# A change to a kernel

A Trainium2 kernel in raw Bass. Each change is traced through the code before it is run; then its result is given, and at the end why.

## The inputs

From the reference program:

~~~python
kernel_name = 'mk_adj_ffn_d1_adj_r2_1a37ab'
_drawn_inputs = setup_inputs
def setup_inputs(seed: int=0):
    np.random.seed(seed)
    _w = jnp.asarray
    def _rec_inputs():
        import jax
        import jax.numpy as jnp
        _gk = jax.random.key(seed)
        x = -0.0002422 + 1 * jax.random.normal(jax.random.fold_in(_gk, 1), (128, 128, 128), jnp.float32)
        _a = jax.random.bernoulli(jax.random.fold_in(_gk, 2), 0.125, (128, 128, 128))
        _a = jnp.logical_or(_a, jnp.swapaxes(_a, -1, -2))
        _a = jnp.logical_or(_a, jnp.eye(128, dtype=bool))
        adj = _a.astype(jnp.int32)
        return (x, adj)
    x, adj = _rec_inputs()
    def _L0_gnn_setup():
        import jax, jax.numpy as jnp
        import numpy as np
        NEG_INF = -9000000000000000.0
        LEAKY_SLOPE = 0.2
        key = jax.random.key(seed)
        k1, k2, k3, k4, k5, k6 = jax.random.split(key, 6)
        B, N, D = (256, 200, 128)
        hidden = jax.random.normal(k1, (B, N, D), dtype=jnp.float32)
        adj = jax.random.randint(k2, (B, N, N), 0, 5, dtype=jnp.int32)
        a0 = jax.random.normal(k3, (D,), dtype=jnp.float32)
        a1 = jax.random.normal(k4, (D,), dtype=jnp.float32)
        a2 = jax.random.normal(k5, (D,), dtype=jnp.float32)
        a3 = jax.random.normal(k6, (D,), dtype=jnp.float32)
        return {'hidden': hidden, 'adj': adj, 'a0': a0, 'a1': a1, 'a2': a2, 'a3': a3}
    _L0_gnn_all = _L0_gnn_setup()
    _L0_gnn_in = {k: v for k, v in _L0_gnn_all.items() if k in ('a0', 'a1', 'a2', 'a3')}
    del _L0_gnn_all
    def _L0_ffn_setup():
        import jax, jax.numpy as jnp
        import numpy as np
        D_MODEL = 128
        N_EXPERTS = 16
        HIDDEN = 256
        SCALE = 0.02
        key = jax.random.key(seed)
        ks = jax.random.split(key, 5)
        x = jax.random.normal(ks[0], (4, 4096, D_MODEL), dtype=jnp.float32)
        gate_w = jax.random.normal(ks[1], (D_MODEL, N_EXPERTS), dtype=jnp.float32) * SCALE
        gate_b = jnp.zeros((N_EXPERTS,), dtype=jnp.float32)
        w1 = jax.random.normal(ks[2], (N_EXPERTS, D_MODEL, HIDDEN), dtype=jnp.float32) * SCALE
        w2 = jax.random.normal(ks[3], (N_EXPERTS, D_MODEL, HIDDEN), dtype=jnp.float32) * SCALE
        w3 = jax.random.normal(ks[4], (N_EXPERTS, HIDDEN, D_MODEL), dtype=jnp.float32) * SCALE
        return {'x': x, 'gate_w': gate_w, 'gate_b': gate_b, 'w1': w1, 'w2': w2, 'w3': w3}
    _L0_ffn_all = _L0_ffn_setup()
    _L0_ffn_in = {k: v for k, v in _L0_ffn_all.items() if k in ('gate_w', 'gate_b', 'w1', 'w2', 'w3')}
    del _L0_ffn_all
    return {'x': x, 'adj': adj, 'L0_gnn_a0': _L0_gnn_in['a0'], 'L0_gnn_a1': _L0_gnn_in['a1'], 'L0_gnn_a2': _L0_gnn_in['a2'], 'L0_gnn_a3': _L0_gnn_in['a3'], 'L0_ffn_gate_w': _L0_ffn_in['gate_w'], 'L0_ffn_gate_b': _L0_ffn_in['gate_b'], 'L0_ffn_w1': _L0_ffn_in['w1'], 'L0_ffn_w2': _L0_ffn_in['w2'], 'L0_ffn_w3': _L0_ffn_in['w3']}
def setup_inputs(seed=0):
    import zlib
    import numpy as np
    out = dict(_drawn_inputs(seed))
    spreads = {'L0_ffn_gate_b': (0.0, 0.8)}
    factors = {'L0_ffn_gate_w': 8.0, 'L0_ffn_w1': 8.0, 'L0_ffn_w2': 8.0, 'L0_ffn_w3': 8.0}
    for name, (base, spread) in spreads.items():
        noise = np.random.default_rng([zlib.crc32(name.encode()), seed]).standard_normal(out[name].shape)
        drawn = base * np.exp(spread * noise) if base else spread * noise
        out[name] = jnp.asarray(drawn.astype(out[name].dtype))
    for name, factor in factors.items():
        out[name] = (out[name] * factor).astype(out[name].dtype)
    return out
~~~

## The kernel

This version passes the check below. Parts that the changes do not touch are left out, as marked.

~~~python
import concourse.bass as bass
from concourse import mybir
from contextlib import ExitStack
def gnn_then_moe(nc: bass.Bass, x, adj, a0, a1, a2, a3, gate_w, gate_b, w1, w2, w3, out):
    f32, bf16, i32, u32, u16 = (mybir.dt.float32, mybir.dt.bfloat16, mybir.dt.int32, mybir.dt.uint32,
                                mybir.dt.uint16)
    ALU, ACT, AX = mybir.AluOpType, mybir.ActivationFunctionType, mybir.AxisListType.X
    ds = bass.ds
    P = 128
    B, N, D = x.shape
    E, _, H = w1.shape
    K = 4
    T = 4
    G = B // T
    C = T * D
    TOP = 2
    EPS = 1e-5
    SLOPE = 0.2
    ROOT = 2.0 ** 28
    SQUARES = 2
    TOKENS = B * N
    HC = H // P
    ROW = D + 6
    ROW2 = ROW + D
    RSTD, SHIFT, G0, SLOT1, G1, DEST = range(D, ROW)
    GATE = [G0, G1]
    W2 = 2 * P
    EW = 2 * H + HC * D
    UNIT = 1024
    AREA = 18 * UNIT
    IDLE = AREA - 3 * W2
    ROWS = E // 2 * AREA
    UP = 2 * H
    S = 12
    SURE = (TOKENS - E * (W2 - 1)) // W2
    PAIRS = TOKENS // W2 - SURE
    TILES = SURE + E // 2 + PAIRS
    TURNS_EACH = TILES // S
    BITS = 18
    MARK = 1 << BITS
    NOWHERE = 1 << 26
    EARLY = G - 6
    EARLY_TURNS = (EARLY * T * P - E * (W2 - 1)) // W2 // S
    LAST = 5
    def spread(a, b):
        n, k = len(a) + len(b), len(a)
        return [a[(i + 1) * k // n - 1] if (i + 1) * k // n > i * k // n else b[i - i * k // n] for i in range(n)]
# ... lines 48 to 50 left out
    first = EARLY_TURNS * S
    TILE = wholes[:first] + spread(mixed[:-LAST], spread(lones, wholes[first:])) + mixed[-LAST:]
    COPIES = [sum({"whole": 1, "lone": 0, "mixed": 2}[TILE[i][0]] for i in range(j % S, j + 1, S))
              for j in range(TILES)]
    HB, SB, XQ = 4, 6, 6
    T2 = 2 * T
    first_list = nc.dram_tensor("first_list", (ROWS, ROW), f32, kind="Internal").ap()
    second_list = nc.dram_tensor("second_list", (ROWS, ROW2), f32, kind="Internal").ap()
    x_v = x.rearrange("b n d -> n b d")
    adj_v = adj.rearrange("b n m -> n b m")
    table_row = nc.dram_tensor("table_row", (P, TOP), i32, kind="Internal").ap()
    out_rows = out.rearrange("b n d -> (b n) d")
    ctx = ExitStack()
    with ctx:
        def sb(name, shape, dt=f32):
            return ctx.enter_context(nc.sbuf_tensor(name, shape, dt))
        def pb(name, shape, dt=f32):
            return ctx.enter_context(nc.psum_tensor(name, shape, dt))
        def sem(name):
            return ctx.enter_context(nc.semaphore(name))
        X = sb("X", [P, XQ, C])
# ... lines 72 to 109 left out
        before = sb("before", [P, TOP * E], bf16)
# ... lines 111 to 140 left out
        behind = sb("behind", [P, TOP, 3 * E])
# ... lines 142 to 173 left out
        padf = sb("padf", [P, TOP, E])
        pads = sb("pads", [P, TOP, E])
        padding = sb("padding", [P, 2, ROW2])
        TURNS = 4
        xin = sb("xin", [P, S, 2, ROW2])
        we = late[:, 0:S * 2 * UP].rearrange("p (u a c) -> p u a c", u=S, a=2)
        xT = sb("xT", [P, 2, W2])
        silu = sb("silu", [P, 2, HC * W2])
        hid = sb("hid", [P, 2, HC * W2])
        bank = [pb(f"bank{i}", [P, 512]) for i in range(4)]
        psS = pb("psS", [P, T, K * D])
        psT, psE, psO, psL = bank
        psG = [psS[:, 0, :], psS[:, 1, :]]
        psU = [psS[:, 2, :], psS[:, 3, :]]
        psX = [bank[0], bank[1]]
        psY = [bank[2], bank[3]]
        s_const = sem("s_const")
        s_const2 = sem("s_const2")
        s_base = sem("s_base")
        s_small = sem("s_small")
        s_x = [sem(f"s_xg{i}") for i in range(XQ)]
        s_adj = [sem(f"s_adj{i}") for i in range(2)]
        s_turn2 = sem("s_turn2")
# ... lines 197 to 261 left out
        s_xn = [sem(f"s_xn{i}") for i in range(TURNS)]
        s_xTp = [sem(f"s_xTp{i}") for i in range(TURNS)]
        s_xT = [sem(f"s_xT{i}") for i in range(TURNS)]
        s_G = [sem(f"s_G{i}") for i in range(TURNS)]
        s_U = [sem(f"s_U{i}") for i in range(TURNS)]
        s_silu = [sem(f"s_silu{i}") for i in range(TURNS)]
        s_hid = [sem(f"s_hid{i}") for i in range(TURNS)]
        s_Y = [sem(f"s_Y{i}") for i in range(TURNS)]
        s_y = [sem(f"s_y{i}") for i in range(TURNS)]
        s_z = [sem(f"s_z{i}") for i in range(S)]
        CONSTS = 12
        AT = 2 * T * E
        def stage_v(p):
            return stage[:, p, :].rearrange("p (t c) -> p t c", t=T)
        def stage_pair(j):
            return stage[:, ds(2 * j % SB, 2), :].rearrange("p a (t c) -> p (a t) c", t=T)
        def wait(eng, s, value):
            if not isinstance(value, int) or value > 0:
                eng.wait_ge(s, value)
        def wait_apart(eng, *waits):
            waits = [(s, v if isinstance(v, int) else eng.snap(v)) for s, v in waits]
            eng.wait_ge(s_const, CONSTS)
            for s, value in waits:
                wait(eng, s, value)
        LAST_LAG = 6
        def steps(body):
            for s in range(-1, G + LAST_LAG):
                body(s, lambda lag: 0 <= s - lag < G)
        def to_send(s):
            if s < G + 2:
                return range(max(s - 7, 0), max(s - 6, 0))
            return {G + 2: range(0), G + 3: range(G - 5, G - 3), G + 4: range(G - 3, G - 2)}.get(s, range(G - 2, G))
        def pair(s, lag):
            return (s - lag) // 2 if 0 < s - lag < G and (s - lag) % 2 else None
        def norms(s):
            return slice(0 if s + 1 < G else 1, 2 if 0 <= s - 4 < G else 1)
        def tiles(eng, body, ahead, r, turns=1, between=None):
            first, end = r * TILES, (r + 1) * TILES
            def fixed(j):
                body(j // S, j % S, lambda d: first <= j + d < end)
            at, last = first // S + turns, (end - 2) // S
            for j in range(first - ahead, at * S):
                fixed(j)
                if between:
                    between(j)
            with eng.Fori(at, last) as n:
                for u in range(S):
                    body(n, u, lambda d: True)
            for j in range(last * S, end + 1):
                fixed(j)
        def wait_in(eng, n, u, d):
            wait(eng, s_in[(u + d) % S], (n + (u + d) // S + 1) * 32)
        def done(eng, sems, n, u, d):
            wait(eng, sems[(u + d) % TURNS], n * (S // TURNS) + (u + d) // TURNS + 1)
        block = ctx.enter_context(nc.Block())
        @block.sync
        def _(sp):
            def load_x(g):
                wait(sp, s_x1, g - XQ + 1)
                sp.dma_start(X[:, g % XQ, :].rearrange("p (t d) -> p t d", t=T),
                             x_v[:, ds(g * T, T), :]).then_inc(s_x[g % XQ], 16)
            def load_adj(g):
                wait(sp, s_squares, g - 1)
                sp.dma_start(adjt[:, g % 2, :].rearrange("p (t d) -> p t d", t=T),
                             adj_v[:, ds(g * T, T), :]).then_inc(s_adj[g % 2], 16)
            def load_expert(e):
                sp.dma_start(wts[:, ds(e * EW, H)], w1[ds(e, 1), :, :].rearrange("e d h -> d (e h)")
                             ).then_inc(s_w, 16)
                sp.dma_start(wts[:, ds(e * EW + H, H)], w2[ds(e, 1), :, :].rearrange("e d h -> d (e h)")
                             ).then_inc(s_w, 16)
                sp.dma_start(wts[:, ds(e * EW + 2 * H, HC * D)].rearrange("p (c o) -> p c o", c=HC),
                             w3[ds(e, 1), :, :].rearrange("e (c p) o -> p (e c) o", p=P)).then_inc(s_w, 16)
# ... lines 334 to 352 left out
            def early_word(r, j):
                return sp.value_load(etable_i[0:1, ds(2 * j, 1)])
            def unit_word(r, i):
                return sp.value_load(table_i[0:1, ds(i, 1), r])
            def whole_word(r, j):
                return unit_word(r, 2 * j)
            def lone_word(r, e):
                return sp.value_load(lone_i[0:1, r, e:e + 1])
            def rows_of(word):
                return nc.s_assert_within(word & (MARK - 1), 0, ROWS - W2,
                                          skip_runtime_bounds_check_because="places lie in their area")
            def copy_weights(word, u, a):
                e = (word >> BITS) & (E - 1)
                sp.dma_start(we[:, u, a, :], wts[:, ds(e * EW, UP)]).then_inc(s_we[u], 16)
            LISTS = ((first_list, ROW), (second_list, ROW2))
            def load_rows(r, word, u, a):
                rows, width = LISTS[r]
                sp.dma_start(xin[:, u, a, 0:width], rows[ds(rows_of(word), P), :]).then_inc(s_in[u], 16)
            def load_whole(r, word, u):
                rows, width = LISTS[r]
                sp.dma_start(xin[:, u, :, 0:width],
                             rows[ds(rows_of(word), W2), :].rearrange("(k p) c -> p k c", p=P)
                             ).then_inc(s_in[u], 16)
                sp.sem_inc(s_in[u], 16)
                copy_weights(word, u, 0)
            def load_tile(r, j):
                kind, i = TILE[j]
                u = j % S
                wait(sp, s_z[u], (r * TURNS_EACH + j // S) * 32)
                if kind == "whole":
                    load_whole(r, whole_word(r, i), u)
# ... lines 384 to 390 left out
            def load_whole_turns(r, word_of):
                with sp.Fori(r * TURNS_EACH + 1, r * TURNS_EACH + EARLY_TURNS) as n:
                    for u in range(S):
                        sp.wait_ge(s_z[u], n * 32)
                        sp.sem_inc(s_turn, 1)
                        load_whole(r, word_of(r, (n - r * TURNS_EACH) * S + u), u)
# ... lines 397 to 415 left out
            for u in range(S - LAST):
                sp.wait_ge(s_z[u], TURNS_EACH * 32)
            for u in range(LAST):
                sp.wait_ge(s_z[S - LAST + u], real[u])
# ... lines 420 to 426 left out
            for u in range(S):
                sp.wait_ge(s_z[u], 2 * TURNS_EACH * 32)
        @block.gpsimd
        def _(pool):
# ... lines 431 to 438 left out
            nc.gpsimd.iota(eiota[:, :], [[1, E]], base=0, channel_multiplier=0,
                           allow_small_or_imprecise_dtypes=True).then_inc(s_const, 1)
            nc.gpsimd.iota(tileno[:, :], [[0, 1]], base=0, channel_multiplier=1,
                           allow_small_or_imprecise_dtypes=True).then_inc(s_const, 1)
            nc.gpsimd.iota(entry[:, :], [[1, 3 * E]], base=0, channel_multiplier=0,
                           allow_small_or_imprecise_dtypes=True).then_inc(s_const2, 1)
            nc.gpsimd.iota(nine[:, :], [[9, E]], base=0, channel_multiplier=0,
                           allow_small_or_imprecise_dtypes=True).then_inc(s_const2, 1)
            nc.gpsimd.iota(odd[:, :], [[0, E // 2], [1, 2]], base=0, channel_multiplier=0,
                           allow_small_or_imprecise_dtypes=True).then_inc(s_const2, 1)
            nc.gpsimd.iota(dest[:, :], [[N, B]], base=0, channel_multiplier=1).then_inc(s_const, 1)
            nc.gpsimd.iota(parity_i[:, :], [[0, 1]], base=0, channel_multiplier=1).then_inc(s_par, 1)
            nc.gpsimd.memset(unit[:, :], 0.0).then_inc(s_const2, 1)
            pool.wait_ge(s_const2, 7)
            nc.gpsimd.memset(unit[0:1, :], float(UNIT)).then_inc(s_const, 1)
            nc.gpsimd.affine_select(out=ident[:, :], in_=ident[:, :], compare_op=ALU.not_equal, fill=1.0,
# ... lines 455 to 460 left out
            def step(s, on):
                if on(5):
                    g = s - 5
                    wait(pool, s_scat[g % SB], g // SB * (T * 16))
                    pool.wait_ge(s_sh, s + 1)
                    nc.gpsimd.tensor_copy(stage_v(g % SB)[:, :, DEST].bitcast(i32), dest[:, ds(g * T, T)]
                                          ).then_inc(s_dest, 1)
                    nc.gpsimd.tensor_copy(stage_v(g % SB)[:, :, RSTD:SHIFT + 1], norm[:, (s + 1) % 2, 1, :, :]
                                          ).then_inc(s_dest, 1)
                if s < G + 4:
                    ln, b = norms(s), s % 2
                    wait(pool, s_st1, min(s + 2, G))
                    wait(pool, s_st2, s - 3)
                    nc.gpsimd.tensor_scalar(veps[:, b, ln, :], stats[:, b, ln, :, 2], 1.0 / D, EPS, ALU.mult, ALU.add
                                            ).then_inc(s_ve, 1)
                    wait(pool, s_sh, s + 1)
                    nc.gpsimd.tensor_scalar(negmean[:, ln, :], stats[:, b, ln, :, 1], -1.0, None, ALU.mult
                                            ).then_inc(s_neg, 1)
                    pool.wait_ge(s_ve, s + 2)
                    wait(pool, s_h, min(s, G))
                    wait(pool, s_scaled, s - 5)
                    wait(pool, s_dest, 2 * (s - 6) + 2)
                    nc.gpsimd.tensor_tensor(norm[:, b, ln, :, 0], veps[:, b, ln, :], minus_half[:, ln, :],
                                            ALU.pow).then_inc(s_rs, 1)
                    pool.wait_ge(s_rs, s + 2)
                    pool.wait_ge(s_neg, s + 2)
                    nc.gpsimd.tensor_tensor(norm[:, b, ln, :, 1], negmean[:, ln, :], norm[:, b, ln, :, 0], ALU.mult
                                            ).then_inc(s_sh, 1)
                if pair(s, 6) is not None:
                    j = pair(s, 6)
                    grp = stage_pair(j)
                    pool.wait_ge(s_g1, j + 1)
                    nc.gpsimd.tensor_tensor(grp[:, :, G1], e2[:, j % 2, :], grp[:, :, G0], ALU.mult
                                            ).then_inc(s_g2, 1)
                for g in to_send(s):
                    pool.wait_ge(s_dest, 2 * g + 2)
                    pool.wait_ge(s_slot, g // 2 + 1)
                    pool.wait_ge(s_g2, g // 2 + 1)
                    for t in range(T):
                        pool.indirect_dma_start(
                            first_list[:, :], bass.IndirectOffsetOnAxis(ap=slot[:, g % SB, t:t + 1], axis=0),
                            stage_v(g % SB)[:, t, :], None).then_inc(s_scat[g % SB], 16)
            steps(step)
            def first_out(n, u, on):
                if on(-1):
                    done(pool, s_y, n, u, -1)
                    pool.sem_inc(s_turn2, 1)
                    u = (u - 1) % S
                    for k in range(2):
                        pool.indirect_dma_start(
                            second_list[:, :],
                            bass.IndirectOffsetOnAxis(ap=xin[:, u, k, SLOT1:SLOT1 + 1].bitcast(i32), axis=0),
                            xin[:, u, k, :], None, bounds_check=ROWS - 1, oob_is_err=False
                        ).then_inc(s_z[u], 16)
            def second_out(n, u, on):
                if on(-1):
                    done(pool, s_y, n, u, -1)
                    pool.sem_inc(s_turn2, 1)
                    u = (u - 1) % S
                    for k in range(2):
                        pool.indirect_dma_start(
                            out_rows[:, :],
                            bass.IndirectOffsetOnAxis(ap=xin[:, u, k, DEST:DEST + 1].bitcast(i32), axis=0),
                            xin[:, u, k, 0:D], None, bounds_check=TOKENS - 1, oob_is_err=False
                        ).then_inc(s_z[u], 16)
            tiles(pool, first_out, 0, 0)
            tiles(pool, second_out, 0, 1)
            for u in range(S):
                pool.wait_ge(s_z[u], len(range(u, TOP * TILES, S)) * 32)
        @block.scalar
        def _(act):
            act.wait_ge(s_const, CONSTS)
            nc.scalar.activation(unused[:, :], minus_half[:, 0, :], ACT.Exp)
            def step(s, on):
                b = s % 2
                if pair(s, 6) is not None:
                    j = pair(s, 6)
                    act.wait_ge(s_gap, j + 1)
# ... lines 539 to 566 left out
                if on(-1):
                    g = s + 1
                    act.wait_ge(s_adj[g % 2], (g // 2 + 1) * 16)
                    wait(act, s_pen, g)
                    nc.scalar.activation(adjb, adjt[:, g % 2, :], ACT.Copy).then_inc(s_adjb, 1)
                if on(2):
                    g = s - 2
                    act.wait_ge(s_probTp, g + 1)
                    wait(act, s_O, g)
                    nc.scalar.activation(probT[:, :], psO[:, :], ACT.Copy).then_inc(s_probT, 1)
                if on(4):
                    g = s - 4
                    act.wait_ge(s_x1Tp, g + 1)
                    wait(act, s_L, g)
                    nc.scalar.activation(x1T[:, :], psE[:, :], ACT.Copy).then_inc(s_x1T, 1)
                if on(-1):
                    g = s + 1
                    act.wait_ge(s_sh, s + 2)
                    wait(act, s_O, g - HB + 1)
                    for t in range(T):
                        last = nc.scalar.activation(h[:, g % HB, t * D:(t + 1) * D], X[:, g % XQ, t * D:(t + 1) * D],
                                                    ACT.Identity, scale=norm[:, b, 0, t, 0:1],
                                                    bias=norm[:, b, 0, t, 1:2])
                    last.then_inc(s_h, 1)
            steps(step)
            def tile(n, u, on):
                w = u % 2
                if on(0):
                    done(act, s_hid, n, u, -2)
                    done(act, s_G, n, u, 0)
                    nc.scalar.activation(silu[:, w, :], psG[w], ACT.Silu).then_inc(s_silu[u % TURNS], 1)
                if on(1):
                    done(act, s_U, n, u, -1)
                    done(act, s_xTp, n, u, 1)
                    nc.scalar.activation(xT[:, 1 - w, :], psX[1 - w][:, 0:W2], ACT.Copy
                                         ).then_inc(s_xT[(u + 1) % TURNS], 1)
            def pad(r, rows, width, e):
                row = act.value_load(padrow[0:1, r, e:e + 1], min_val=0, max_val=ROWS - P)
                act.dma_start(rows[ds(row, P), :], padding[:, 0, 0:width]).then_inc(s_padded[r], 16)
            def table_and_pads(j):
                if j == 4:
                    act.wait_ge(s_pad, 2)
# ... lines 609 to 614 left out
                    act.dma_start(table_i[:, :, :], table_row[:, :].rearrange("(o p) c -> o p c", o=1)
                                  ).then_inc(s_table, 16)
                if 4 <= j < 4 + E:
                    pad(0, first_list, ROW, j - 4)
                if 4 + E <= j < 4 + 2 * E:
                    pad(1, second_list, ROW2, j - 4 - E)
            tiles(act, tile, 1, 0, 3, table_and_pads)
            tiles(act, tile, 1, 1)
        @block.vector
        def _(dve):
            v = nc.vector
            def constants():
                dve.wait_ge(s_const, CONSTS)
                for r in range(TOP):
# ... lines 629 to 632 left out
                for r in range(TOP):
                    v.tensor_tensor(base[:, r * E:(r + 1) * E], up[:, :], sign[:, r, 0, :], ALU.mult
                                    ).then_inc(s_base, 1)
                v.tensor_scalar(upr[:, :], up[:, :], float(UNIT), None, ALU.mult).then_inc(s_base, 1)
                dve.wait_ge(s_base, 6)
                for r in range(TOP):
# ... lines 639 to 647 left out
                v.tensor_scalar(mean[:, :], ident[:, :], 0.0, 1.0 / D, ALU.mult, ALU.add)
                v.tensor_scalar(minusb[:, :], ident[:, :], -1.0, None, ALU.mult).then_inc(s_base, 1)
            def places():
                dve.wait_ge(s_par, 1)
                dve.wait_ge(s_base, 9)
                link(v.tensor_scalar(parity_i[:, :], parity_i[:, :], 1, W2.bit_length() - 1, ALU.bitwise_and,
                                     ALU.logical_shift_left))
                v.tensor_scalar(swap[:, :], parity_i[:, :], -float(W2), None, ALU.add)
                link(v.scalar_tensor_tensor(nine[:, :], eiota[:, :], float(MARK), upr[:, :], ALU.mult, ALU.add))
                for r in range(TOP):
                    for a in (0, 1):
                        v.scalar_tensor_tensor(place[:, r, a, :], odd[:, :], swap[:, 0:1], nine[:, :], ALU.mult, ALU.add)
                    last = v.scalar_tensor_tensor(place[:, r, 2, :], odd[:, :], -float(P), nine[:, :], ALU.mult, ALU.add)
                link(last)
            links = [0]
            def link(ins):
                links[0] += 1
                ins.then_inc(s_mid, 1)
                dve.wait_ge(s_mid, links[0])
            def two_stats(b, ln, t, rows):
                return v.bn_stats(stats[:, b, ln, t:t + 2, :].rearrange("p t c -> p (t c)"), rows)
            def early_list():
# ... lines 670 to 686 left out
            def step(s, on):
# ... lines 688 to 700 left out
                if on(-1):
                    g = s + 1
                    dve.wait_ge(s_x[g % XQ], (g // XQ + 1) * 16)
                    wait(dve, s_sh, s)
                    for t in range(0, T, 2):
# ... lines 706 to 721 left out
                if on(2):
                    g, p = s - 2, s % 2
                    dve.wait_ge(s_leaky, g + 1)
                    v.tensor_reduce(negmax[:, p, :], prob[:, p, :].rearrange("p (t d) -> p t d", t=T),
                                    AX, ALU.max, negate=True).then_inc(s_nm, 1)
                if on(5):
                    g = s - 5
# ... lines 729 to 732 left out
                if pair(s, 6) is not None:
                    j = pair(s, 6)
                    q, grp = j % 2, stage_pair(j)
                    dve.wait_ge(s_e2, j + 1)
                    v.tensor_scalar(den[:, :], e2[:, q, :], 1.0, None, ALU.add).then_inc(s_den, 1)
                    dve.wait_ge(s_cum, j + 1)
                    dve.wait_ge(s_L, min(s - 4, G))
# ... lines 740 to 748 left out
                    with nc.allow_low_precision(reason="whole numbers under 2 ** 24"):
                        v.tensor_reduce(grp[:, :, SLOT1].bitcast(i32), hit[:, :, E:2 * E], AX, ALU.add,
                                        apply_absolute_value=True)
                        v.tensor_reduce(slot[:, ds(2 * j % SB, 2), :].rearrange("p a t -> p (a t)"),
                                        hit[:, :, 0:E], AX, ALU.add, apply_absolute_value=True).then_inc(s_slot, 1)
                if on(3):
                    g, q = s - 3, (s - 3) % 2
# ... lines 756 to 818 left out
            v.tensor_copy(count_i[:, :, :], total).then_inc(s_counted, 1)
            def lists(j):
                every = [P, TOP, 3 * E]
                first = (slice(None), slice(None), 0, slice(None))
                whole, unit_bits = W2.bit_length() - 1, P.bit_length() - 1
                if j == -2:
                    dve.wait_ge(s_counted, 1)
                    v.tensor_tensor(pads[:, :, :], count[:, :, :], sign[first], ALU.mult)
                    v.tensor_scalar(units_i[:, :, :], count_i[:, :, :], unit_bits, None, ALU.arith_shift_right)
                    v.tensor_scalar(half_i[:, :, :], count_i[:, :, :], unit_bits, 1, ALU.arith_shift_right,
                                    ALU.bitwise_and)
                    link(v.tensor_scalar(full_i[:, :, :], count_i[:, :, :], whole, 1, ALU.arith_shift_right,
                                         ALU.logical_shift_left))
                if j == -1:
                    v.tensor_copy(seq[:, :, 2 * E:3 * E], half_i[:, :, :])
                    v.tensor_tensor(seq[:, :, E:2 * E], full_i[:, :, :], early[:, :, :], ALU.subtract)
                    v.tensor_copy(skip[:, :, 2 * E:3 * E], full_i[:, :, :])
                    v.scalar_tensor_tensor(steps_f[:, :, :], units_i[:, :, :], float(P), sign[first], ALU.mult, ALU.mult)
                    link(v.tensor_tensor(padf[:, :, :], pads[:, :, :], fstart[:, :, :], ALU.add))
                if j == 0:
                    v.tensor_tensor(lone_i[:, :, :], steps_f[:, :, :], place[:, :, 2, :], ALU.add).then_inc(s_lone, 1)
                    for r in range(TOP):
                        last = v.tensor_tensor_scan(upto[:, r, :], seq[:, r, :], zeroE[:, :], 0.0, ALU.add, ALU.add)
                    link(last)
                if j == 1:
                    v.tensor_scalar(left[:, :], eiota[0:1, 0:S], -2.0, upto[0:1, 0, 3 * E - 1:3 * E],
                                    ALU.mult, ALU.add)
                    v.tensor_scalar(past[:, :, :], upto[:, :, :], tileno[:, 0:1], None, ALU.is_le)
                    link(v.tensor_tensor(behind[:, :, :], upto[:, :, :], seq[:, :, :], ALU.subtract))
                if j == 2:
                    v.tensor_copy(padrow[:, :, :], padf[:, :, :]).then_inc(s_padrow, 1)
                    v.tensor_scalar(left_f[:, :], left[:, :], 2 * (SURE + PAIRS) - 2 * (S - 1) - 1.5, 32.0, ALU.is_gt,
                                    ALU.mult)
                    v.tensor_reduce(which[:, :], past[:, :, :], AX, ALU.add)
                    link(v.tensor_scalar(within[:, :, :], behind[:, :, :], -1.0, tileno[:, 0:1], ALU.mult, ALU.add))
                if j == 3:
                    v.tensor_scalar(real_i[:, :], left_f[:, :], float((TURNS_EACH - 1) * 32), None, ALU.add
                                    ).then_inc(s_real, 1)
                    v.tensor_scalar(idle[:, :], which[:, :], 3.0 * E - 0.5, None, ALU.is_gt)
                    v.tensor_tensor(mine[:, :, :], entry[:, :].unsqueeze(1).to_broadcast(every),
                                    which[:, :].unsqueeze(2).to_broadcast(every), ALU.is_equal)
                    link(v.tensor_tensor(within2[:, :, :], within[:, :, :], skip[:, :, :], ALU.add))
                if j == 4:
                    link(v.scalar_tensor_tensor(within3[:, :, :], within2[:, :, :], float(P),
                                                sign[:, :, :, :].rearrange("p r a e -> p r (a e)"), ALU.mult, ALU.mult))
                    link(v.tensor_tensor(within4[:, :, :], within3[:, :, :],
                                         place[:, :, :, :].rearrange("p r a e -> p r (a e)"), ALU.add))
                if j == 5:
                    link(v.tensor_tensor(myword[:, :, :], within4[:, :, :], mine[:, :, :], ALU.mult))
                    link(v.tensor_reduce(word[:, :], myword[:, :, :], AX, ALU.add))
                if j == 6:
                    v.scalar_tensor_tensor(table[:, :], idle[:, :], float(IDLE), word[:, :], ALU.mult, ALU.add
                                           ).then_inc(s_tab, 1)
            def tile(r, n, u, on):
                w = u % 2
                if on(0):
                    done(dve, s_Y, n, u, -2)
                    done(dve, s_U, n, u, 0)
                    done(dve, s_silu, n, u, 0)
                    v.tensor_tensor(hid[:, w, :], silu[:, w, :], psU[w], ALU.mult).then_inc(s_hid[u % TURNS], 1)
                if on(2) and r == 0:
                    k = (u + 2) % S
                    wait_in(dve, n, u, 2)
                    for t in range(2):
                        last = v.tensor_scalar(xin[:, k, t, ROW:ROW2], xin[:, k, t, 0:D], xin[:, k, t, RSTD:RSTD + 1],
                                               xin[:, k, t, SHIFT:SHIFT + 1], ALU.mult, ALU.add)
                    last.then_inc(s_xn[k % TURNS], 1)
                if on(-1):
                    k = (u - 1) % S
                    done(dve, s_Y, n, u, -1)
                    for t in range(2):
                        at = xin[:, k, t, 0:D]
                        last = v.scalar_tensor_tensor(at, psY[1 - w][:, t * D:(t + 1) * D],
                                                      xin[:, k, t, GATE[r]:GATE[r] + 1], at, ALU.mult, ALU.add)
                    last.then_inc(s_y[k % TURNS], 1)
            tiles(dve, lambda n, u, on: tile(0, n, u, on), 2, 0, 1, lists)
            tiles(dve, lambda n, u, on: tile(1, n, u, on), 2, 1)
        @block.tensor
        def _(pe):
            mm = nc.tensor.matmul
            pe.wait_ge(s_const, CONSTS)
            def step(s, on):
                def turn_rows():
                    pe.wait_ge(s_h, s + 1)
                    wait(pe, s_hT, s)
                    for t in range(T):
                        last = nc.tensor.transpose(psT[:, t * D:(t + 1) * D], h[:, s % HB, t * D:(t + 1) * D],
                                                   ident[:, :])
                    last.then_inc(s_hTp, 1)
                if on(0) and s != 1:
                    turn_rows()
                if s == 0:
                    pe.wait_ge(s_small, 6 * 16)
                    pe.wait_ge(s_base, 9)
                    mm(psL[:, 0:E], mean[:, :], gwt[:, :], start=True, stop=True).then_inc(s_wmean, 1)
                if on(1):
                    g = s - 1
# ... lines 916 to 951 left out
                if s == G + 3:
                    pe.wait_ge(s_etab, 1)
                    mm(psT[0:1, P:2 * P], etable[:, 0:1], ident[:, :], start=True, stop=True).then_inc(s_etabT, 1)
                if pair(s, 5) is not None:
                    j = pair(s, 5)
                    pe.wait_ge(s_oh, j + 1)
                    wait(pe, s_before, j)
                    if 2 * j == EARLY:
                        mm(psT[:, 0:E], ones[:, :], before[:, 0:E], start=True, stop=True).then_inc(s_ecount, 1)
                    wait(pe, s_hit, j)
                    LE = TOP * E
# ... lines 963 to 985 left out
            pe.wait_ge(s_hit, G // 2)
            mm(psL[:, 0:TOP * E], ones[:, :], before[:, :], start=True, stop=True).then_inc(s_count, 1)
            def expert(word):
                return (word >> BITS) & (E - 1)
            def experts_early(r, j):
                return [expert(pe.value_load(etable_i[0:1, ds(2 * j, 1)]))] * 2
            def experts_whole(r, j):
                return [expert(pe.value_load(table_i[0:1, ds(2 * j, 1), r]))] * 2
            def experts_of(r, j):
                kind, i = TILE[j]
                if kind == "lone":
                    return [2 * i, 2 * i + 1]
                if kind == "mixed":
                    return [expert(pe.value_load(table_i[0:1, ds(2 * SURE + 2 * i + a, 1), r])) for a in range(2)]
                return (experts_whole if r or j >= EARLY_TURNS * S else experts_early)(r, i)
            def weights_whole(r, n, u):
                wait(pe, s_we[u], (r * COPIES[TILES - S + u] + n - r * TURNS_EACH + 1) * 16)
                return [(we[:, u, 0, :], slice(0, W2))]
            def weights_of(r, j):
                kind, i = TILE[j]
                u, halves = j % S, (slice(0, P), slice(P, W2))
                if kind == "whole":
                    wait(pe, s_we[u], (r * COPIES[TILES - S + u] + COPIES[j]) * 16)
                    return [(we[:, u, 0, :], slice(0, W2))]
                if kind == "mixed":
                    wait(pe, s_we[u], (r * COPIES[TILES - S + u] + COPIES[j]) * 16)
                    return [(we[:, u, a, :], halves[a]) for a in range(2)]
                return [(wts[:, e * EW:e * EW + UP], halves[a]) for a, e in enumerate((2 * i, 2 * i + 1))]
            def tile(r, n, u, weights, experts, ahead=True):
                w = u % 2
                if weights:
                    done(pe, s_hid, n, u, -2)
                    done(pe, s_xT, n, u, 0)
                    parts = weights()
                    for half, out, s_out in ((0, psG[w], s_G), (1, psU[w], s_U)):
                        for at, rows in parts:
                            for c in range(HC):
                                last = mm(out[:, c * W2 + rows.start:c * W2 + rows.stop],
                                          at[:, half * H + c * P:half * H + (c + 1) * P], xT[:, w, rows],
                                          start=True, stop=True)
                        last.then_inc(s_out[u % TURNS], 1)
                if experts:
                    e = experts()
                if ahead:
                    k = (u + 1) % S
                    if weights:
                        done(pe, s_xT, n, u, -1)
                    if r == 0:
                        done(pe, s_xn, n, u, 1)
                    wait_in(pe, n, u, 1)
                    for t in range(2):
                        last = nc.tensor.transpose(psX[1 - w][:, t * P:(t + 1) * P], xin[:, k, t, ROW:ROW2],
                                                   ident[:, :])
                    last.then_inc(s_xTp[k % TURNS], 1)
                if experts:
                    k = (u - 1) % S
                    done(pe, s_y, n, u, -3)
                    done(pe, s_hid, n, u, -1)
                    for t in range(2):
                        for c in range(HC):
                            at = c * W2 + t * P
                            last = mm(psY[1 - w][:, t * D:(t + 1) * D], hid[:, 1 - w, at:at + P],
                                      wts[:, ds(e[t] * EW + (UP + c * D), D)],
                                      start=(c == 0), stop=(c == HC - 1))
                    last.then_inc(s_Y[k % TURNS], 1)
            def tile_at(r, j):
                tile(r, r * TURNS_EACH + j // S, j % S,
                     (lambda: weights_of(r, j)) if 0 <= j < TILES else None,
                     (lambda: experts_of(r, j - 1)) if j > 0 else None, j + 1 < TILES)
            for r in range(TOP):
                experts_first = experts_whole if r else experts_early
                tile_at(r, -1)
                for j in range(S):
                    tile_at(r, j)
                    if r == 0 and j == 2:
                        pe.wait_ge(s_counted, 1)
                with pe.Fori(r * TURNS_EACH + 1, r * TURNS_EACH + EARLY_TURNS) as n:
                    for u in range(S):
                        tile(r, n, u, lambda: weights_whole(r, n, u),
                             lambda: experts_first(r, (n - r * TURNS_EACH) * S + u - 1))
                if r == 0:
                    pe.wait_ge(s_table, 16)
                for j in range(EARLY_TURNS * S, TILES + 1):
                    tile_at(r, j)
_INS = ['x', 'adj', 'L0_gnn_a0', 'L0_gnn_a1', 'L0_gnn_a2', 'L0_gnn_a3', 'L0_ffn_gate_w', 'L0_ffn_gate_b',
        'L0_ffn_w1', 'L0_ffn_w2', 'L0_ffn_w3']
_OUTS = [((128, 128, 128), 'float32')]
def kernel(**inputs):
    import numpy as _np
# ... lines 1075 to 1079 left out
    for name in _INS:
        a = _np.ascontiguousarray(inputs[name])
        arrays[f"in_{name}_dram"] = a
        args.append(nc.dram_tensor(f"in_{name}_dram", a.shape, _mybir.dt.from_np(a.dtype), kind="ExternalInput").ap())
    for i, (shape, dtype) in enumerate(_OUTS):
        dt = _mybir.dt.from_np(_np.dtype(dtype))
        args.append(nc.dram_tensor(f"out_{i}_dram", shape, dt, kind="ExternalOutput").ap())
# ... lines 1087 to 1091 left out
~~~

## The check

Each version is built for the chip and then run in the instruction-level simulator with its race detector on. The run must end, and the outputs must be finite and agree with the reference within bounds. A version can fail by a data race, a semaphore race, a deadlock, NaN or inf, wrong values, a read of memory that it has not written, or a refusal by the build. The simulator fills memory that was never written with NaN and refuses most reads of bytes that still belong to an earlier tile.

## Change 1, to the kernel above

~~~diff
--- before.py
+++ after.py
@@ -177,9 +177,10 @@
         TURNS = 4
         xin = sb("xin", [P, S, 2, ROW2])
         we = late[:, 0:S * 2 * UP].rearrange("p (u a c) -> p u a c", u=S, a=2)
-        xT = sb("xT", [P, 2, W2])
+        HIDS, XTS = 4, 3
         silu = sb("silu", [P, 2, HC * W2])
-        hid = sb("hid", [P, 2, HC * W2])
+        hid = X[:, 0:HIDS, :]
+        xT = X[:, HIDS:XQ, :].rearrange("p a (b w) -> p (a b) w", w=W2)
         bank = [pb(f"bank{i}", [P, 512]) for i in range(4)]
         psS = pb("psS", [P, T, K * D])
         psT, psE, psO, psL = bank
@@ -295,19 +296,28 @@
             return (s - lag) // 2 if 0 < s - lag < G and (s - lag) % 2 else None
         def norms(s):
             return slice(0 if s + 1 < G else 1, 2 if 0 <= s - 4 < G else 1)
-        def tiles(eng, body, ahead, r, turns=1, between=None):
+        LEAD, LAG = 3, 2
+        def turned_after(i):
+            return {-1: [0, 1], 0: [2], 1: [LEAD, LEAD + 1]}.get(i, [i + LEAD])
+        def normed_after(i):
+            return {-1: [0, 1, 2], 0: [LEAD, LEAD + 1]}.get(i, [i + LEAD + 1])
+        def offsets(i, after):
+            if i is None:
+                return [after(S)[0] - S]
+            return [k - i for k in after(i) if k < TILES]
+        def tiles(eng, body, r, behind, turns=1, between=None):
             first, end = r * TILES, (r + 1) * TILES
             def fixed(j):
-                body(j // S, j % S, lambda d: first <= j + d < end)
+                body(j // S, j % S, j - first, lambda d: first <= j + d < end)
             at, last = first // S + turns, (end - 2) // S
-            for j in range(first - ahead, at * S):
+            for j in range(first - 1, at * S):
                 fixed(j)
                 if between:
                     between(j)
             with eng.Fori(at, last) as n:
                 for u in range(S):
-                    body(n, u, lambda d: True)
-            for j in range(last * S, end + 1):
+                    body(n, u, None, lambda d: True)
+            for j in range(last * S, end + behind):
                 fixed(j)
         def wait_in(eng, n, u, d):
             wait(eng, s_in[(u + d) % S], (n + (u + d) // S + 1) * 32)
@@ -501,7 +511,7 @@
                             first_list[:, :], bass.IndirectOffsetOnAxis(ap=slot[:, g % SB, t:t + 1], axis=0),
                             stage_v(g % SB)[:, t, :], None).then_inc(s_scat[g % SB], 16)
             steps(step)
-            def first_out(n, u, on):
+            def first_out(n, u, i, on):
                 if on(-1):
                     done(pool, s_y, n, u, -1)
                     pool.sem_inc(s_turn2, 1)
@@ -512,7 +522,7 @@
                             bass.IndirectOffsetOnAxis(ap=xin[:, u, k, SLOT1:SLOT1 + 1].bitcast(i32), axis=0),
                             xin[:, u, k, :], None, bounds_check=ROWS - 1, oob_is_err=False
                         ).then_inc(s_z[u], 16)
-            def second_out(n, u, on):
+            def second_out(n, u, i, on):
                 if on(-1):
                     done(pool, s_y, n, u, -1)
                     pool.sem_inc(s_turn2, 1)
@@ -523,8 +533,8 @@
                             bass.IndirectOffsetOnAxis(ap=xin[:, u, k, DEST:DEST + 1].bitcast(i32), axis=0),
                             xin[:, u, k, 0:D], None, bounds_check=TOKENS - 1, oob_is_err=False
                         ).then_inc(s_z[u], 16)
-            tiles(pool, first_out, 0, 0)
-            tiles(pool, second_out, 0, 1)
+            tiles(pool, first_out, 0, 1)
+            tiles(pool, second_out, 1, 1)
             for u in range(S):
                 pool.wait_ge(s_z[u], len(range(u, TOP * TILES, S)) * 32)
         @block.scalar
@@ -589,17 +599,16 @@
                                                     bias=norm[:, b, 0, t, 1:2])
                     last.then_inc(s_h, 1)
             steps(step)
-            def tile(n, u, on):
-                w = u % 2
+            def tile(n, u, i, on):
                 if on(0):
                     done(act, s_hid, n, u, -2)
                     done(act, s_G, n, u, 0)
-                    nc.scalar.activation(silu[:, w, :], psG[w], ACT.Silu).then_inc(s_silu[u % TURNS], 1)
-                if on(1):
-                    done(act, s_U, n, u, -1)
-                    done(act, s_xTp, n, u, 1)
-                    nc.scalar.activation(xT[:, 1 - w, :], psX[1 - w][:, 0:W2], ACT.Copy
-                                         ).then_inc(s_xT[(u + 1) % TURNS], 1)
+                    nc.scalar.activation(silu[:, u % 2, :], psG[u % 2], ACT.Silu).then_inc(s_silu[u % TURNS], 1)
+                for d in offsets(i, turned_after):
+                    k = (u + d) % S
+                    done(act, s_U, n, u, d - XTS)
+                    done(act, s_xTp, n, u, d)
+                    nc.scalar.activation(xT[:, k % XTS, :], psX[k % 2][:, 0:W2], ACT.Copy).then_inc(s_xT[k % TURNS], 1)
             def pad(r, rows, width, e):
                 row = act.value_load(padrow[0:1, r, e:e + 1], min_val=0, max_val=ROWS - P)
                 act.dma_start(rows[ds(row, P), :], padding[:, 0, 0:width]).then_inc(s_padded[r], 16)
@@ -618,8 +627,8 @@
                     pad(0, first_list, ROW, j - 4)
                 if 4 + E <= j < 4 + 2 * E:
                     pad(1, second_list, ROW2, j - 4 - E)
-            tiles(act, tile, 1, 0, 3, table_and_pads)
-            tiles(act, tile, 1, 1)
+            tiles(act, tile, 0, 0, 3, table_and_pads)
+            tiles(act, tile, 1, 0)
         @block.vector
         def _(dve):
             v = nc.vector
@@ -869,30 +878,34 @@
                 if j == 6:
                     v.scalar_tensor_tensor(table[:, :], idle[:, :], float(IDLE), word[:, :], ALU.mult, ALU.add
                                            ).then_inc(s_tab, 1)
-            def tile(r, n, u, on):
-                w = u % 2
+            def tile(r, n, u, i, on):
                 if on(0):
-                    done(dve, s_Y, n, u, -2)
+                    done(dve, s_Y, n, u, -HIDS)
                     done(dve, s_U, n, u, 0)
                     done(dve, s_silu, n, u, 0)
-                    v.tensor_tensor(hid[:, w, :], silu[:, w, :], psU[w], ALU.mult).then_inc(s_hid[u % TURNS], 1)
-                if on(2) and r == 0:
-                    k = (u + 2) % S
-                    wait_in(dve, n, u, 2)
-                    for t in range(2):
-                        last = v.tensor_scalar(xin[:, k, t, ROW:ROW2], xin[:, k, t, 0:D], xin[:, k, t, RSTD:RSTD + 1],
-                                               xin[:, k, t, SHIFT:SHIFT + 1], ALU.mult, ALU.add)
-                    last.then_inc(s_xn[k % TURNS], 1)
-                if on(-1):
-                    k = (u - 1) % S
-                    done(dve, s_Y, n, u, -1)
+                    v.tensor_tensor(hid[:, u % HIDS, :], silu[:, u % 2, :], psU[u % 2], ALU.mult
+                                    ).then_inc(s_hid[u % TURNS], 1)
+                if r == 0:
+                    for d in offsets(i, normed_after):
+                        k = (u + d) % S
+                        wait_in(dve, n, u, d)
+                        for t in range(2):
+                            last = v.tensor_scalar(xin[:, k, t, ROW:ROW2], xin[:, k, t, 0:D], xin[:, k, t, RSTD:RSTD + 1],
+                                                   xin[:, k, t, SHIFT:SHIFT + 1], ALU.mult, ALU.add)
+                        last.then_inc(s_xn[k % TURNS], 1)
+                if on(-LAG):
+                    k = (u - LAG) % S
+                    done(dve, s_Y, n, u, -LAG)
                     for t in range(2):
                         at = xin[:, k, t, 0:D]
-                        last = v.scalar_tensor_tensor(at, psY[1 - w][:, t * D:(t + 1) * D],
+                        last = v.scalar_tensor_tensor(at, psY[k % 2][:, t * D:(t + 1) * D],
                                                       xin[:, k, t, GATE[r]:GATE[r] + 1], at, ALU.mult, ALU.add)
                     last.then_inc(s_y[k % TURNS], 1)
-            tiles(dve, lambda n, u, on: tile(0, n, u, on), 2, 0, 1, lists)
-            tiles(dve, lambda n, u, on: tile(1, n, u, on), 2, 1)
+            def lists_after(j):
+                for i in (-2, -1) if j < 0 else (j,):
+                    lists(i)
+            tiles(dve, lambda n, u, i, on: tile(0, n, u, i, on), 0, LAG, 1, lists_after)
+            tiles(dve, lambda n, u, i, on: tile(1, n, u, i, on), 1, LAG)
         @block.tensor
         def _(pe):
             mm = nc.tensor.matmul
@@ -1011,47 +1024,45 @@
                     wait(pe, s_we[u], (r * COPIES[TILES - S + u] + COPIES[j]) * 16)
                     return [(we[:, u, a, :], halves[a]) for a in range(2)]
                 return [(wts[:, e * EW:e * EW + UP], halves[a]) for a, e in enumerate((2 * i, 2 * i + 1))]
-            def tile(r, n, u, weights, experts, ahead=True):
-                w = u % 2
+            def tile(r, n, u, i, weights, experts):
                 if weights:
-                    done(pe, s_hid, n, u, -2)
                     done(pe, s_xT, n, u, 0)
                     parts = weights()
-                    for half, out, s_out in ((0, psG[w], s_G), (1, psU[w], s_U)):
+                    for half, out, s_out, s_free in ((0, psG[u % 2], s_G, s_silu), (1, psU[u % 2], s_U, s_hid)):
+                        done(pe, s_free, n, u, -2)
                         for at, rows in parts:
                             for c in range(HC):
                                 last = mm(out[:, c * W2 + rows.start:c * W2 + rows.stop],
-                                          at[:, half * H + c * P:half * H + (c + 1) * P], xT[:, w, rows],
+                                          at[:, half * H + c * P:half * H + (c + 1) * P], xT[:, u % XTS, rows],
                                           start=True, stop=True)
                         last.then_inc(s_out[u % TURNS], 1)
                 if experts:
                     e = experts()
-                if ahead:
-                    k = (u + 1) % S
-                    if weights:
-                        done(pe, s_xT, n, u, -1)
+                for d in offsets(i, turned_after):
+                    k = (u + d) % S
+                    done(pe, s_xT, n, u, d - 2)
                     if r == 0:
-                        done(pe, s_xn, n, u, 1)
-                    wait_in(pe, n, u, 1)
+                        done(pe, s_xn, n, u, d)
+                    wait_in(pe, n, u, d)
                     for t in range(2):
-                        last = nc.tensor.transpose(psX[1 - w][:, t * P:(t + 1) * P], xin[:, k, t, ROW:ROW2],
+                        last = nc.tensor.transpose(psX[k % 2][:, t * P:(t + 1) * P], xin[:, k, t, ROW:ROW2],
                                                    ident[:, :])
                     last.then_inc(s_xTp[k % TURNS], 1)
                 if experts:
-                    k = (u - 1) % S
-                    done(pe, s_y, n, u, -3)
-                    done(pe, s_hid, n, u, -1)
+                    k = (u - LAG) % S
+                    done(pe, s_y, n, u, -LAG - 2)
+                    done(pe, s_hid, n, u, -LAG)
                     for t in range(2):
                         for c in range(HC):
                             at = c * W2 + t * P
-                            last = mm(psY[1 - w][:, t * D:(t + 1) * D], hid[:, 1 - w, at:at + P],
+                            last = mm(psY[k % 2][:, t * D:(t + 1) * D], hid[:, k % HIDS, at:at + P],
                                       wts[:, ds(e[t] * EW + (UP + c * D), D)],
                                       start=(c == 0), stop=(c == HC - 1))
                     last.then_inc(s_Y[k % TURNS], 1)
             def tile_at(r, j):
-                tile(r, r * TURNS_EACH + j // S, j % S,
+                tile(r, r * TURNS_EACH + j // S, j % S, j,
                      (lambda: weights_of(r, j)) if 0 <= j < TILES else None,
-                     (lambda: experts_of(r, j - 1)) if j > 0 else None, j + 1 < TILES)
+                     (lambda: experts_of(r, j - LAG)) if j >= LAG else None)
             for r in range(TOP):
                 experts_first = experts_whole if r else experts_early
                 tile_at(r, -1)
@@ -1061,11 +1072,11 @@
                         pe.wait_ge(s_counted, 1)
                 with pe.Fori(r * TURNS_EACH + 1, r * TURNS_EACH + EARLY_TURNS) as n:
                     for u in range(S):
-                        tile(r, n, u, lambda: weights_whole(r, n, u),
-                             lambda: experts_first(r, (n - r * TURNS_EACH) * S + u - 1))
+                        tile(r, n, u, None, lambda: weights_whole(r, n, u),
+                             lambda: experts_first(r, (n - r * TURNS_EACH) * S + u - LAG))
                 if r == 0:
                     pe.wait_ge(s_table, 16)
-                for j in range(EARLY_TURNS * S, TILES + 1):
+                for j in range(EARLY_TURNS * S, TILES + LAG):
                     tile_at(r, j)
 _INS = ['x', 'adj', 'L0_gnn_a0', 'L0_gnn_a1', 'L0_gnn_a2', 'L0_gnn_a3', 'L0_ffn_gate_w', 'L0_ffn_gate_b',
         'L0_ffn_w1', 'L0_ffn_w2', 'L0_ffn_w3']
~~~

### Trace

1. Hunks in order.
- Buffers: `hid` becomes `X[:, 0:4, :]`, and `xT` becomes a view of `X[:, 4:6, :]` with 4 places of 256, of which XTS=3 are used.
- `tiles`: new LEAD/LAG helpers. The loop starts at `first-1`, ends at `end+behind`, and the body gets `i`.
- Pool: signatures and calls only.
- Scalar: silu keeps two places. The xT copies run at `offsets(i, turned_after)` and wait on s_U at d-3.
- Vector: hid has 4 places waiting on s_Y at -4, norms run at `normed_after`, and the y update moves to lag 2. `lists_after` joins lists(-2) and lists(-1).
- Tensor: s_silu frees psG, s_hid frees psU, transposes run further ahead, and psY work sits at lag 2.

2. Constants. T=4, G=32, C=512, W2=256, HC=2. SURE=(16384-16*255)//256=48, PAIRS=16, TILES=72, TURNS_EACH=6, EARLY=26, EARLY_TURNS=9232//256//12=3. 72 is a multiple of 12, 4, 3 and 2, so `k % XTS`, `k % HIDS` and `k % 2` continue unbroken between passes.

3. Are the views well shaped? HC*W2=512=C, so `hid[:, u % HIDS, :]` matches silu and psU. For xT, a steps 512 and b steps 256, so (a b) merges to one step of 256. Dim 0 stays the partition, and the dtype is f32 as before. SBUF use drops by the two removed tensors. Shapes are sound.

4. Who else touches X when the views are first written? The last loads, g=26..31, fill places 2,3,4,5,0,1.
- The first xT write follows `done(act, s_xTp, n, u, d)`. That transpose follows `done(pe, s_xn, n, u, d)`, and s_xn is raised by Vector after all of its `step` calls. Scalar's own reads of X (the h activations) are covered by the same wait: Tensor has passed `pe.wait_ge(s_h, s + 1)` for every step before that transpose.
- The first hid write waits on s_U and s_silu of tile 0, which Tensor and Scalar raise after their steps. The Trainium skill (the PSUM page) states that ScalarE and VectorE queues are strict FIFO and that matmuls complete in program order, so these increments cover earlier reads.
- Pool's printed step never names X; its scatters read `stage_v`. The sync loads were awaited through s_x by Vector.
- Some lines of `step` on Vector, Scalar and Tensor are left out, but any X read there precedes the same increments. The old bytes are dead when overwritten.

5. Coverage of `offsets`. turned: i=-1 gives tiles 0,1; i=0 gives 2; i=1 gives 3,4; i=2 gives 5. normed: -1 gives 0,1,2; 0 gives 3,4; 1 gives 5. The loop form None gives d=3 and d=4, which joins on at i=12. At the end i=69 would turn 72, dropped by `k < TILES`. Each tile appears once.

6. Do loop bounds agree?
- Scalar r=0: fixed -1..35, loop 36..59, fixed 60..71. Its lag-0 work ends at 71, so behind=0 is enough.
- Vector r=0: fixed to 73. At j=73, n=6, u=1, d=-2 gives sems[3] with value 18-1+1=18, which is tile 71.
- Pool starts at -1, where `on(-1)` is false, and ends at 72 with tile 71.
- For r=1, j=71 has `on(0)` and `on(-2)` false because first=72.
- Tensor: range(36, 74) reaches Y of 70 and 71. At j=36 experts_of(34) is early, since 34<36.
The parameter `behind` hides the tensor of that name only inside `tiles`.

7. xT and psX hazards, middle tile j=20. Scalar copies 23 into place 2, last used by tile 20, after `done(act, s_U, n, u, d - XTS)` for tile 20. U follows G on Tensor, so both reads are over. Tensor's transpose of 23 enters psX[1] after xT 21, that bank's previous reader. G20 waits for xT 20. Bank and place reuse close.

8. Does psG lose protection with the removed common `done(pe, s_hid, n, u, -2)`? psG[0] is read only by the silu activation, and `done(pe, s_free, n, u, -2)` with s_silu covers tile 18. psU's only reader is the hid multiply, covered by s_hid before the U matmuls. silu place 0 is rewritten after hid 18. Nothing is lost.

9. hid and psY. hid[0] for tile 20 waits s_Y of 16. Y18 reads hid[2] after s_hid 18, and writes psY[0] after y16. Vector reads psY[0] for 18 after s_Y 18. These counts match.

10. First-use banks: could tile 1's earlier transpose hit psE (bank 1) while it is being read? Its s_xT wait is value 0 and skipped, but s_xn 1 follows Vector's whole step sequence. The last printed reader, `activation(x1T[:, :], psE[:, :]`, is Scalar's at s=35. The logit matmul that uses x1T sits in left-out lines; Vector's wait for `s_L` implies that matmul, hence that copy, is finished. psL holds the counts and is psY[1]; Y1 now issues at j=3, after `pe.wait_ge(s_counted, 1)` and hid 1. Both orders hold as far as printed.

11. Deadlock in the prologue?
- Vector norms 0,1,2; Tensor turns 0,1; Scalar copies 0,1.
- Tensor 0: G0,U0; transpose 2 needs xT 0 and xn 2. Scalar silu 0, copy 2. Vector hid 0, norms 3,4.
- Tensor 1: G1,U1; transpose 3 needs xT 1, and 4 needs xT 2 and xn 4, all available. Scalar silu 1, copy 3 (U0), copy 4 (U1).
- Tensor 2: U2 needs hid 0; transpose 5 needs xn 5, which Vector issues after hid 1; Y0 needs hid 0.
No cycle.

12. Steady state: Tensor j needs xn j+3 (Vector j-1), xT j+1 (Scalar j-2), y j-4 (Vector j-2), hid j-2. Vector j needs U j and silu j, and input j+4, whose slot was freed by tile j-8, already past y. Scalar j needs xTp j+3, issued by Tensor j before its Y work. Only earlier iterations or earlier same-iteration points are awaited.

13. Pass change. Vector finishes y71 before r=1, so the sync waits on s_z are met. Tensor at r=1, i=-1 waits xT 70 and 71 for transposes 72 and 73. Scalar copies 72 after U69 and 73 after U70. The r=1 transposes use no s_xn, as second_list rows already carry ROW:ROW2. Clear.

14. `lists_after(-1)` runs -2 then -1 adjacently. lists(-2) ends in `link(...)`, whose wait covers half_i, units_i, pads and full_i before lists(-1) reads them. The Trainium skill (VectorE page) says the DRAIN after each op does not make a same-engine read after write safe and that such a semaphore does; it is present. The table wait in `table_and_pads` is partly left out; lists(6) follows hid 6, needing silu 6 but no later Scalar work.

15. Forecast. No reuse lacks a wait and no cycle appeared. The riskiest new access is laying hid and xT over X; `done(pe, s_xn, n, u, d)`, with Vector's waits on s_U and s_silu, closes it. Residual risk lies in left-out lines. A pass is expected.

Verdict before the run: it passes the check (chance of passing: 86 in 100).

### Result

The version passed the check. It also gave the right result on a Trainium2 chip.

## Why change 1 passed

A near version failed with a data race:

~~~text
PsumBankConflict: PSUM bank conflict (core 0): PE WRITE(bank3) and the earlier Activation READ(bank3) both use PSUM bank 3, partitions 0-31, and nothing orders them: the earlier instruction is Activation instruction #602 and engine PE is only synchronized with Activation instructions through #601.
Prior Instruction I-6615 : ACT Activation wait:S[s_xTp1]>=2 out=[dt.float32@X_set+2560:[[3072, 128], [1, 256]]] in=[dt.float32@bank3_set:[[512, 128], [1, 256]], 0, 1, 0] func=ActivationFunctionType.Copy  update:S[s_xT1]++1
[cut]
~~~

From that version to this one (the hunks that bear on the fault; 4 others are left out):

~~~diff
--- before.py
+++ after.py
@@ -185,8 +185,8 @@
         psS = pb("psS", [P, T, K * D])
         psT, psE, psO, psL = bank
-        psG = [psS[:, 0, :], psS[:, 1, :], bank[0][:, :]]
-        psU = [psS[:, 2, :], psS[:, 3, :], bank[1][:, :]]
-        psX = [bank[2][:, 0:W2], bank[3][:, 0:W2]]
-        psY = [bank[3][:, W2:2 * W2], bank[2][:, W2:2 * W2]]
+        psG = [psS[:, 0, :], psS[:, 1, :]]
+        psU = [psS[:, 2, :], psS[:, 3, :]]
+        psX = [bank[0], bank[1]]
+        psY = [bank[2], bank[3]]
         s_const = sem("s_const")
         s_const2 = sem("s_const2")
@@ -297,5 +297,5 @@
         def norms(s):
             return slice(0 if s + 1 < G else 1, 2 if 0 <= s - 4 < G else 1)
-        LEAD, LAG = 3, 3
+        LEAD, LAG = 3, 2
         def turned_after(i):
             return {-1: [0, 1], 0: [2], 1: [LEAD, LEAD + 1]}.get(i, [i + LEAD])
~~~

The tightest place is Tensor's Y matmuls running while Scalar still copies transposed rows out of PSUM. Nothing makes a Y matmul wait for the newest xT copy: it waits on `s_y` and `s_hid`, while the transpose just before it waits on xT of d-2. The code makes this safe by layout: `psX = [bank[0], bank[1]]` and `psY = [bank[2], bank[3]]` share no bank.

The near version put both in banks 2 and 3, in different columns. Its message names the copy waiting `S[s_xTp1]>=2` into X offset 2560, place 2 of xT: tile 5, reading bank 3. The Tensor write is cut off. It is likely Y0 into `bank[3][:, W2:2 * W2]` at tile 3, with LAG 3. There PE had awaited xT 4 and xn 6; Vector norms tile 6 after hid 2, hence after silu 2, likely instruction #601. The copy of tile 5 is the next Scalar instruction, #602.

The rule comes from the PSUM skill page and the message: two engines on one bank and quadrant conflict even at disjoint columns. Here Tensor and Vector alone use the Y banks in this phase, ordered by `s_Y` and `s_y`.

The trace in hindsight. Steps 7 and 9 decided it: transpose 23 waits for copy 21 before re-entering bank 1, and Y18 waits for y16 before re-entering bank 2. The trace did not state outright that psX and psY share no bank, the separation the near version lost. Steps 4, 10, 13 and 14 rested partly on left-out lines (X readers, the logit matmul, the loads, the table wait); the simulator run settles those doubts for races and deadlock there, and the separate chip run gave the right result.

To carry over. When transposes or matmuls are moved further ahead in a pipeline, list for each PSUM bank every engine that touches it and find the wait between each pair; disjoint columns of one bank do not replace that wait.
